# A change to a kernel

A Trainium2 kernel in raw Bass. Each change is traced through the code before it is run; then its result is given, and at the end why.

## The kernel

This version passes the check below. Parts that the changes do not touch are left out, as marked.

~~~python
from contextlib import ExitStack
import concourse.bass as bass
from concourse import mybir
F32 = mybir.dt.float32
F16 = mybir.dt.float16
BF16 = mybir.dt.bfloat16
I16 = mybir.dt.int16
I32 = mybir.dt.int32
ALU = mybir.AluOpType
ACT = mybir.ActivationFunctionType
AX = mybir.AxisListType
P = 128
# ... lines 13 to 16 left out
class Link:
    def __init__(self, eng, sem):
        self.eng, self.sem, self.base, self.k = eng, sem, 0, 0
    def loop(self, i, per):
        self.start, self.per = self.base + self.k, per
        self.base = self.start + i * per
        self.k = 0
    def end_loop(self, n):
        assert self.k == self.per, (self.k, self.per)
        self.base, self.k = self.start + n * self.per, 0
    def __call__(self, ins, wait=True):
        ins.then_inc(self.sem, 1)
        self.k += 1
        if wait:
            self.eng.wait_ge(self.sem, self.base + self.k)
def build(nc, x, src, dst, typ, wf, wb, wloop, bf, bb, bself, w1, att_src, att_dst, b1, out):
    N, D = x.shape
    H, F_HEAD = att_src.shape
    R = wf.shape[0]
    E = src.shape[0]
    NB = -(-N // P)
    HALF = 8
# ... lines 39 to 44 stand in the diff
    TQ = T // 16
    IT2 = T // 16
    ARENA = 85120 // 4
    WREG = max(R * 2 * D, NB * D, 2 * T * H)
    SB = 7
    assert NB % SB == 0
    OB = 8
    OG = (NB - 1) // OB
    FULL = E // P
    REST = E - FULL * P
    with ExitStack() as ctx:
        def sb(name, shape, dt):
            return ctx.enter_context(nc.sbuf_tensor(name, shape, dt))
        def sem(name):
            return ctx.enter_context(nc.semaphore(name))
        bank = [ctx.enter_context(nc.psum_tensor(f"bank{i}", [P, 512], F32)) for i in range(8)]
        iota_row = sb("iota_row", [P, T], F16)
        iota_part = sb("iota_part", [P, 1], F32)
        ident16 = sb("ident16", [P, P], F16)
        ident32 = sb("ident32", [P, P], F32)
# ... lines 65 to 70 stand in the diff
            size = {F32: 4, I32: 4, F16: 2, BF16: 2}[dt]
            n = 1
            for d in shape:
                n *= d
            words = -(-n * size // 4)
            assert at % 4 == 0 and at // 4 + words <= ARENA, (at, words)
            v = arena[:, at // 4:at // 4 + words]
            if dt != F32:
                v = v.bitcast(dt)
            v = v[:, 0:n]
            if len(shape) == 2:
                v = v.rearrange("p (a b) -> p a b", b=shape[1])
            if len(shape) == 3:
                v = v.rearrange("p (a b c) -> p a b c", b=shape[1], c=shape[2])
            return v, at + 4 * words
        col, at = carve(0, [3, TG * P], I32)
        sort_at = at
# ... lines 88 to 95 stand in the diff
        oloc, at = carve(at, [STEP, P], F16)
        oblk, at = carve(at, [STEP, NB], F16)
        olocT16, at = carve(at, [STEP, P], F16)
        olocT32, at = carve(at, [STEP, P], F32)
        oblkT_all, at = carve(at, [STEP, P], F16)
        oblkT = oblkT_all[0:64]
# ... lines 102 to 113 stand in the diff
        ckb, at = carve(at, [T], F32)
        sort_end = at
        accf, at = carve(0, [NB * (D + H)], F32)
        rows, at = carve(at, [16, D + H], F32)
        acc0 = accf[:, 0:NB * D]
        oh, at = carve(at, [16, P], F32)
        ohT, at = carve(at, [16, P], F32)
        segmax, at1 = carve(0, [TQ * P], F32)
        locT, at1 = carve(at1, [TQ * P], F16)
# ... lines 123 to 127 left out
        wrel = wreg[:, 0:R * 2 * D].rearrange("p (r c o) -> p r c o", c=2, o=D)
# ... lines 129 to 134 left out
        sblk = [sb(f"sblk{s}", [P, T], I16) for s in range(2)]
        deg = [sb(f"deg{s}", [P, NB], F32) for s in range(2)]
        inv = [sb(f"inv{s}", [P, NB], F32) for s in range(2)]
# ... lines 138 to 144 left out
        minus1 = sb("minus1", [P, 1], F32)
        xin = sb("xin", [P, D], F32)
        xh = sb("xh", [P, D], F32)
        hT = sb("hT", [P, 2, P], F32)
        stage = sb("stage", [P, 2, 4 * D], F32)
# ... lines 150 to 173 left out
        hTd = scratch("hTd", (NB * P, 2 * P))
# ... lines 175 to 184 left out
        dv = sem("dv")
        a_oh = sem("a_oh")
        a_used = sem("a_used")
# ... lines 188 to 190 left out
        s_oh = sem("s_oh")
        s_tr = sem("s_tr")
        s_trcopied = sem("s_trcopied")
        s_c = sem("s_c")
        s_h = sem("s_h")
        s_g = sem("s_g")
        s_eq = sem("s_eq")
        s_rk = sem("s_rk")
        s_pos = sem("s_pos")
        p_oh = sem("p_oh")
# ... lines 201 to 206 left out
        w_in = sem("w_in")
        wb_in = sem("wb_in")
# ... lines 209 to 218 left out
        hT_in = sem("hT_in")
        loop_psum = sem("loop_psum")
        self_ready = sem("self_ready")
        self_out = sem("self_out")
# ... lines 223 to 229 stand in the diff
        oh_ready = sem("oh_ready")
        agg_done = sem("agg_done")
        acc_free = sem("acc_free")
# ... lines 233 to 270 left out
        pace = sem("pace")
# ... lines 272 to 274 left out
        w_all = sem("w_all")
# ... lines 276 to 280 left out
        gathered = [sem(f"gathered{u}") for u in range(16)]
        stage_sem = [[sem(f"table_out{s}_{j}") for j in range(2)] for s in range(2)]
# ... lines 283 to 289 left out
        def _(sp):
# ... lines 291 to 310 left out
            sp.dma_start(wrel, wf.rearrange("r (c i) o -> i r c o", i=P)).then_inc(w_in, 16)
            def table_rows(s, it):
                rows_of = table[s].rearrange("(n r) d -> n (r d)", r=R)
                for j in range(4):
                    sp.wait_ge(rel_copied, 8 * (s * NB + it) + 2 * (j + 1))
                    sp.dma_start(rows_of[bass.ds(it * P, P), j * 4 * D:(j + 1) * 4 * D], stage[:, j % 2, :]).then_inc(stage_sem[s][j % 2], 16)
            with sp.Fori(0, NB) as it:
                sp.wait_ge(xin_used, it + 1)
                sp.dma_start(xin[:, :], xpad[bass.ds(it * P, P), :]).then_inc(xin_in, 16)
                sp.wait_ge(hT_ready, it + 1)
                sp.dma_start(hTd[bass.ds(it * P, P), :], hT[:, :, :].rearrange("p c n -> p (c n)")).then_inc(hT_out, 16)
# ... lines 322 to 337 stand in the diff
                sp.wait_ge(n_grow, it + 1)
                sp.dma_start(gtab[bass.ds(it * P, P), :], grow[:, 0:D + H]).then_inc(n_out, 16)
                sp.dma_start(stab[bass.ds(it * P, P), :], grow[:, D:D + H]).then_inc(n_out, 16)
# ... lines 341 to 350 left out
        def _(pool):
            link = Link(pool, consts)
            pool.iota(iota_row[:, :], pattern=[[1, T]], base=0, channel_multiplier=0, allow_small_or_imprecise_dtypes=True).then_inc(consts, 1)
            pool.iota(iota_part[:, :], pattern=[[0, 1]], base=0, channel_multiplier=1, allow_small_or_imprecise_dtypes=True).then_inc(consts, 1)
            link.base = 2
            link(pool.memset(ident16[:, :], 0.0))
            link(pool.affine_select(out=ident16[:, :], in_=ident16[:, :], compare_op=ALU.not_equal, fill=1.0, base=0, pattern=[[-1, P]], channel_multiplier=1))
# ... lines 358 to 368 stand in the diff
                    for h in range(2):
                        half = 2 * (k * IT2 + it) + h
                        pool.wait_ge(free, half + 1)
                        pool.sem_inc(pace, 1)
                        pool.tensor_copy(idxst[:, h, :], idx[:, bass.ds(it * 16 + h * HALF, HALF)]).then_inc(idx_copied, 1)
                        pool.wait_ge(idx_copied, half + 1)
                        pool.sem_inc(pace, 1)
# ... lines 376 to 381 stand in the diff
                    pool.wait_ge(stage_sem[s][q], 16 * (2 * NB + 1))
                gather(s, table[s], lambda u: rows[:, u, 0:D], sidx[s], rows_free)
            pool.wait_ge(n_out, 32 * NB + 32)
            pool.wait_ge(idx_ready, 1)
# ... lines 386 to 392 stand in the diff
                act.wait_ge(col_psum, n + 1)
                nc.scalar.copy(col[:, n // TG, (n % TG) * P:(n % TG + 1) * P], bank[n % 2][:, 0:P]).then_inc(col_taken, 1)
            act.wait_ge(var_ready, 1)
            nc.scalar.activation(rstd[:, :], mv[:, :, 1], ACT.Sqrt, bias=eps[:, 0:1]).then_inc(std_ready, 1)
            act.wait_ge(consts, NCONST)
            act.sem_inc(hT_out, 16)
# ... lines 399 to 432 stand in the diff
            with act.Fori(0, NB) as it:
                act.wait_ge(n_T, it + 1)
                nc.scalar.activation(hT[:, :, :], bank[0][:, 0:2 * P].rearrange("p (c n) -> p c n", n=P), ACT.Relu).then_inc(n_hT, 1)
                act.wait_ge(n_out, 32 * (it + 1))
                act.sem_inc(pace, 1)
                act.wait_ge(n_psum, it + 1)
                nc.scalar.copy(grow[:, :], bank[1][:, 0:D + 2 * H]).then_inc(n_grow, 1)
            with act.Fori(0, IT2) as it:
                for h in range(2):
                    for u in range(h * HALF, (h + 1) * HALF):
                        act.wait_ge(gathered[u], 16 * (2 * IT2 + it + 1))
# ... lines 444 to 459 left out
            with act.Fori(0, IT2) as it:
# ... lines 461 to 466 left out
                for h in range(2):
                    for u in range(h * HALF, (h + 1) * HALF):
                        act.wait_ge(gathered[u], 16 * (3 * IT2 + it + 1))
                    act.sem_inc(pace, 1)
                    nc.scalar.copy(rows[:, h * HALF:(h + 1) * HALF, D:D + H], score[:, h * HALF:(h + 1) * HALF, :]).then_inc(weights_in, 1)
        @block.tensor
        def _(pe):
            pe.wait_ge(consts, NCONST)
            pe.wait_ge(nat_ready, 1)
            for n in range(NG):
                if n >= 2:
# ... lines 478 to 483 stand in the diff
                if s:
                    pe.wait_ge(p_taken, s)
                nc.tensor.matmul(bank[6][:, 0:NB], zero16[:, 0:P], zero16[:, 0:NB], start=True, stop=False)
# ... lines 487 to 493 stand in the diff
                nc.tensor.matmul(bank[6][:, 0:NB], zero16[:, 0:P], zero16[:, 0:NB], start=False, stop=True).then_inc(a_done, 1)
# ... lines 495 to 563 stand in the diff
                        mm.then_inc(p_used, 1)
                for c in range(2):
# ... lines 566 to 584 stand in the diff
                    mm = nc.tensor.transpose(bank[0][:, c * P:(c + 1) * P], xh[:, c * P:(c + 1) * P], ident32[:, :])
                mm.then_inc(n_T, 1)
                pe.wait_ge(n_hT, it + 1)
                pe.wait_ge(n_used, it + 1)
                for c in range(2):
                    mm = nc.tensor.matmul(bank[1][:, 0:D + 2 * H], hT[:, c, :], w1x[:, c, :], start=(c == 0), stop=(c == 1))
                mm.then_inc(n_psum, 1)
            pe.wait_ge(gm_T, 1)
            nc.tensor.transpose(bank[2][0:H, 0:P], gmd[:, :], ident32[:, :]).then_inc(gm_mm, 1)
# ... lines 594 to 596 left out
            with pe.Fori(0, TQ) as q:
                pe.wait_ge(f_stage, q + 1)
                for j in range(2):
                    mm = nc.tensor.transpose(bank[0][:, j * P:(j + 1) * P], stg[:, j, :], ident32[:, :])
# ... lines 601 to 604 left out
            with pe.Fori(0, IT2) as it:
                for h in range(2):
                    pe.wait_ge(oh_ready, 16 * (2 * IT2 + it) + HALF * (h + 1))
                    for u in range(HALF):
                        mm = nc.tensor.matmul(bank[2 + h][:, u * H:(u + 1) * H], oh[:, h * HALF + u, :],
# ... lines 610 to 612 left out
            with pe.Fori(0, IT2) as it:
                for q in range(4):
# ... lines 615 to 617 left out
                    for u in range(4):
                        mm = nc.tensor.transpose(bank[q % 2][:, u * P:(u + 1) * P], oh[:, 4 * q + u, :], ident32[:, :])
                    mm.then_inc(l_T, 1)
                pe.wait_ge(l_ohT, 4 * it + 4)
                for u in range(16):
                    if u % HALF == 0:
                        blks = load_blocks(mybir.EngineType.PE, 0, it * 16 + u)
                    blk = blks[u % HALF]
                    mm = nc.tensor.matmul(bank[2][:, u * 2 * H:(u + 1) * 2 * H], ohT[:, u, :],
                                          tab2[:, bass.ds(blk * 2 * H, 2 * H)], start=True, stop=True)
                mm.then_inc(l_look, 1)
                for h in range(2):
# ... lines 630 to 636 stand in the diff
        @block.vector
        def _(dve):
            V = nc.vector
            link = Link(dve, dv)
            V.memset(nat[:, 1:3, :, :], 0).then_inc(dv, 1)
            link.base = 1
# ... lines 643 to 665 left out
            dve.wait_ge(w_all, 16 * 8)
            for c in range(2):
                for j in range(2):
                    link(V.tensor_tensor(xh[:, :], w1x[:, c, 0:D], att_rows[:, j, :], ALU.mult))
                    link(V.tensor_reduce(w1x[:, c, D + j * H:D + (j + 1) * H], xh[:, :].rearrange("p (h f) -> p h f", h=H), AX.X, ALU.add))
            dve.sem_inc(xin_used, 1)
            dve.sem_inc(self_out, 16)
            dve.wait_ge(consts, NCONST)
# ... lines 674 to 708 stand in the diff
                dve.wait_ge(b_tot, 2 * (s + 1))
                link(V.tensor_scalar(toti[:, :], bank[7][:, 0:NB], 127.0, None, ALU.add))
                link(V.tensor_scalar(toti[:, :], toti[:, :], 7, None, ALU.arith_shift_right))
                link(V.tensor_copy(tot[:, :], toti[:, :]))
# ... lines 713 to 743 stand in the diff
                            dve.sem_inc(xin_used, 1)
                            dve.wait_ge(loop_psum, it + 1)
                            V.scalar_tensor_tensor(selfst[:, :], bank[7][:, 0:D], 2.0, selfst[:, :], ALU.mult, ALU.add).then_inc(self_ready, 1)
                link.end_loop(ITS)
# ... lines 748 to 768 stand in the diff
                    link(V.tensor_scalar(sloc[s][:, cs], bank[c][:, 0:TH], -1.0, None, ALU.add))
                    link(V.tensor_copy(ckb[:, cs], bank[2 + c][:, 0:TH]))
                    link(V.scalar_tensor_tensor(sidx[s][:, cs], bank[4 + c][:, 0:TH], 1024.0, ckb[:, cs], ALU.mult, ALU.add))
                dve.sem_inc(p_taken, 1)
            for s in range(2):
                link(V.tensor_scalar(has[s][:, :], deg[s][:, :], 0.0, None, ALU.is_gt), wait=False)
                link(V.tensor_scalar(inv[s][:, :], deg[s][:, :], 1.0, None, ALU.max))
# ... lines 776 to 782 stand in the diff
            def blocks_of(s, t):
                return load_blocks(mybir.EngineType.DVE, s, t)
            dve.wait_ge(acc_in, 16)
            for s in range(2):
                with dve.Fori(0, IT2) as it:
                    for h in range(2):
                        dve.wait_ge(rows_free, 2 * (s * IT2 + it) + h + 1)
                        dve.sem_inc(pace, 1)
                        blks = blocks_of(s, it * 16 + h * HALF)
                        one_hots_ready(s, it, h)
                        for u in range(h * HALF, (h + 1) * HALF):
                            blk = blks[u % HALF]
# ... lines 795 to 803 stand in the diff
                for s in range(2):
                    a = acc0[:, bass.ds(b * D, D)]
                    link(V.scalar_tensor_tensor(a, bias_rows[:, 1 + s, :], has[s][:, bass.ds(b, 1)], a, ALU.mult, ALU.add))
            link.end_loop(NB)
# ... lines 808 to 877 left out
            with dve.Fori(0, IT2) as it:
# ... lines 879 to 889 left out
                def message(u):
                    dve.wait_ge(gathered[u], 16 * (3 * IT2 + it + 1))
                    r = rows[:, u, 0:D].rearrange("p (h f) -> p h f", h=H)
                    V.tensor_tensor(r, r, score[:, u, :].unsqueeze(2).to_broadcast([P, H, F_HEAD]), ALU.mult).then_inc(msg_ready, 1)
                def add(u, blk):
# ... lines 895 to 901 stand in the diff
                    for u in range(h * HALF, (h + 1) * HALF):
                        message(u)
                        if u % HALF >= 2:
                            add(u - 2, blks[u % HALF - 2])
# ... lines 906 to 912 stand in the diff
            link(V.reciprocal(rden[:, :, :], rden[:, :, :]))
            dve.wait_ge(x1_in, 16)
            groups = [(g * OB, OB) for g in range(OG)] + [(NB - 1, 1)]
            for b0, n in groups:
                for b in range(b0, b0 + n):
                    r = af[:, b, 0:D].rearrange("p (h f) -> p h f", h=H)
                    link(V.tensor_tensor(r, r, rden[:, b, :].unsqueeze(2).to_broadcast([P, H, F_HEAD]), ALU.mult), wait=False)
                    link(V.tensor_tensor(x_all[:, b, :], x_all[:, b, :], bias_rows[:, 3, :], ALU.add))
# ... lines 921 to 938 left out
~~~

## The check

Each version is built for the chip and then run in the instruction-level simulator with its race detector on. The run must end, and the outputs must be finite and agree with the reference within bounds. A version can fail by a data race, a semaphore race, a deadlock, NaN or inf, wrong values, a read of memory that it has not written, or a refusal by the build. The simulator fills memory that was never written with NaN and refuses most reads of bytes that still belong to an earlier tile. The race detector takes semaphore waits and drains, with what follows from them, as order. Queue order serves between TensorE's matmuls and transposes, except in the row-tile case below; on another engine it does not order a compute instruction's write after an earlier compute instruction's read, whatever the distance. It also counts as data races, when nothing orders them, two engines on one PSUM bank and 32-partition quadrant, reads included; two matmuls from different row tiles of one tiling mode into one bank and quadrant; and two Pool instructions in which different Q7 cores both read or both write the same 16 partitions, the cores being counted from each operand's start partition. A wait on an engine's compute instruction covers its earlier compute instructions. Most reads of SBUF or PSUM bytes last written under another tensor's name are refused, padding included.

## Change 1, to the kernel above

~~~diff
--- before.py
+++ after.py
@@ -39,6 +39,8 @@
     STEP = 2 * HALF
     ET = -(-E // (P * STEP)) * STEP
     ITS = ET // STEP
+    EC = ET + STEP
+    STEPS = 2 * ITS + 2
     TG = -(-ET // P)
     T = -(-(E // P + NB) // 16) * 16
     TH = T // 2
@@ -65,6 +67,7 @@
         before16 = sb("before16", [P, P], F16)
         above32 = sb("above32", [P, P], F32)
         ones32 = sb("ones32", [P, P], F32)
+        ones16 = sb("ones16", [P, P], F16)
         zero16 = sb("zero16", [P, 512], F16)
         arena = sb("arena", [P, ARENA], F32)
         def carve(at, shape, dt):
@@ -88,8 +91,8 @@
         nat, at = carve(at, [3, TG, P], I32)
         natf, at = carve(at, [3, TG, P], F32)
         at = sort_at
-        keyloc, at = carve(at, [ET], F32)
-        keyblk, at = carve(at, [ET], F32)
+        keyloc, at = carve(at, [EC], F32)
+        keyblk, at = carve(at, [EC], F32)
         pay, at = carve(at, [3, ET], F32)
         tmpi, at = carve(at, [2, ET], I32)
         posf, at = carve(at, [ET], F32)
@@ -102,12 +105,13 @@
         hist, at = carve(at, [STEP, NB], F32)
         gsel, at = carve(at, [HALF, NB], F32)
         gs, at = carve(at, [HALF], F32)
-        rk, at = carve(at, [STEP], F32)
-        junk, at = carve(at, [P], F16)
+        equal, at = carve(at, [HALF, P], F16)
+        blkT, at = carve(at, [T], F16)
         cnt, at = carve(at, [NB], F32)
         tot, at = carve(at, [NB], F32)
         toti, at = carve(at, [NB], I32)
         tend, at = carve(at, [NB], F32)
+        tendT, at = carve(at, [1], F32)
         ohi, at = carve(at, [4, T], F16)
         olo, at = carve(at, [4, 3 * P], F16)
         olo = olo.rearrange("p a (k e) -> p a k e", e=P)
@@ -223,7 +227,13 @@
         self_stored = sem("self_stored")
         rel_psum = sem("rel_psum")
         rel_copied = sem("rel_copied")
-        node_mm_done = sem("node_mm_done")
+        tend_ready = sem("tend_ready")
+        tend_psum = sem("tend_psum")
+        tend_cmp = sem("tend_cmp")
+        blk_psum = sem("blk_psum")
+        blk_taken = sem("blk_taken")
+        s_wide = sem("s_wide")
+        s_rank = sem("s_rank")
         acc_in = sem("acc_in")
         idx_copied = sem("idx_copied")
         rows_free = sem("rows_free")
@@ -322,16 +332,16 @@
                 sp.wait_ge(self_ready, it + 1)
                 sp.dma_start(xself[bass.ds(it * P, P), :], selfst[:, :]).then_inc(self_out, 16)
                 table_rows(0, it)
-            sp.wait_ge(node_mm_done, NB)
+            sp.wait_ge(rel_psum, 8 * NB)
             sp.dma_start(wrel, wb.rearrange("r (c i) o -> i r c o", i=P)).then_inc(wb_in, 16)
             sp.wait_ge(hT_out, 16 * (NB + 1))
-            with sp.Fori(0, NB) as it:
-                sp.wait_ge(node_mm_done, NB + it)
-                sp.dma_start(hT[:, :, :].rearrange("p c n -> p (c n)"), hTd[bass.ds(it * P, P), :]).then_inc(hT_in, 16)
-                table_rows(1, it)
             sp.wait_ge(p_taken, 2)
             sp.wait_ge(self_out, 16 * (NB + 1))
             sp.dma_start(acc0.rearrange("p (b d) -> p b d", d=D), xself.rearrange("(b p) d -> p b d", p=P)).then_inc(acc_in, 16)
+            with sp.Fori(0, NB) as it:
+                sp.wait_ge(rel_psum, 8 * (NB + it))
+                sp.dma_start(hT[:, :, :].rearrange("p c n -> p (c n)"), hTd[bass.ds(it * P, P), :]).then_inc(hT_in, 16)
+                table_rows(1, it)
             sp.wait_ge(x1_ready, 1)
             sp.dma_start(x1d.rearrange("(b p) d -> p b d", p=P), acc0.rearrange("p (b d) -> p b d", d=D)).then_inc(x1_out, 16)
             with sp.Fori(0, NB) as it:
@@ -358,11 +368,12 @@
             link(pool.memset(ident32[:, :], 0.0))
             link(pool.affine_select(out=ident32[:, :], in_=ident32[:, :], compare_op=ALU.not_equal, fill=1.0, base=0, pattern=[[-1, P]], channel_multiplier=1))
             link(pool.memset(before16[:, :], 0.0))
-            link(pool.affine_select(out=before16[:, :], in_=before16[:, :], compare_op=ALU.is_gt, fill=-1.0, base=0, pattern=[[-1, P]], channel_multiplier=1))
+            link(pool.affine_select(out=before16[:, :], in_=before16[:, :], compare_op=ALU.is_gt, fill=-1.0, base=0, pattern=[[1, P]], channel_multiplier=-1))
             link(pool.memset(above32[:, :], 1.0))
             link(pool.affine_select(out=above32[:, :], in_=above32[:, :], compare_op=ALU.is_gt, fill=0.0, base=0, pattern=[[1, P]], channel_multiplier=-1))
             link(pool.memset(ones32[:, :], 1.0))
             link(pool.memset(zero16[:, :], 0.0))
+            link(pool.memset(ones16[:, :], 1.0))
             link(pool.memset(oblkT[:, :, :], 0.0))
             def gather(k, from_table, to, idx, free):
                 with pool.Fori(0, IT2) as it:
@@ -376,6 +387,16 @@
                         for u in range(HALF):
                             pool.indirect_dma_start(to(h * HALF + u), None, from_table,
                                                     bass.IndirectOffsetOnAxis(idxst[:, h, u:u + 1], 0)).then_inc(gathered[h * HALF + u], 16)
+            for s in range(2):
+                def widen(n, h):
+                    pool.wait_ge(s_trcopied, 2 * (s * (STEPS - 1) + n) + 1)
+                    pool.sem_inc(pace, 1)
+                    hs = slice(h * HALF, (h + 1) * HALF)
+                    pool.tensor_copy(olocT32[:, hs, :], olocT16[:, hs, :]).then_inc(s_wide, 1)
+                widen(0, 0)
+                with pool.Fori(0, ITS) as it:
+                    widen(2 * it + 1, 1)
+                    widen(2 * it + 2, 0)
             pool.wait_ge(p_taken, 2)
             for s in range(2):
                 for q in range(2):
@@ -386,7 +407,7 @@
             gather(2, stab, lambda u: ast[:, u, :], sidx[0], rows_free)
             pool.wait_ge(b_stage, TQ)
             gather(3, gtab, lambda u: rows[:, u, :], sidx[0], rows_free)
-        NCONST = 13
+        NCONST = 14
         @block.scalar
         def _(act):
             for n in range(NG):
@@ -399,34 +420,40 @@
             for s in range(2):
                 for q in range(2):
                     act.sem_inc(stage_sem[s][q], 16)
+            def relation_rows(s, it, groups, b0):
+                for g in groups:
+                    n = 8 * (s * NB + it) + g
+                    if g % 2 == 0:
+                        act.wait_ge(stage_sem[s][g // 2 % 2], 16 * (2 * it + g // 4 + 1))
+                        act.sem_inc(pace, 1)
+                    act.wait_ge(rel_psum, n + 1)
+                    nc.scalar.copy(stage[:, g // 2 % 2, (g % 2) * 2 * D:(g % 2 + 1) * 2 * D], bank[b0 + g % 2][:, :]).then_inc(rel_copied, 1)
             for s in range(2):
-                def relation_rows(it, groups):
-                    for g in groups:
-                        n = 8 * (s * NB + it) + g
-                        if g % 2 == 0:
-                            act.wait_ge(stage_sem[s][g // 2 % 2], 16 * (2 * it + g // 4 + 1))
-                            act.sem_inc(pace, 1)
-                        act.wait_ge(rel_psum, n + 1)
-                        nc.scalar.copy(stage[:, g // 2 % 2, (g % 2) * 2 * D:(g % 2 + 1) * 2 * D], bank[6 + g % 2][:, :]).then_inc(rel_copied, 1)
+                def turned(n, h):
+                    hs = slice(h * HALF, (h + 1) * HALF)
+                    act.wait_ge(s_tr, s * (STEPS - 1) + n + 1)
+                    nc.scalar.copy(olocT16[:, hs, :], bank[0][:, :].bitcast(F16).rearrange("p (t e) -> p t e", e=P)).then_inc(s_trcopied, 1)
+                    nc.scalar.copy(oblkT[0:NB, hs, :], bank[1][0:NB, :].bitcast(F16).rearrange("p (t e) -> p t e", e=P)).then_inc(s_trcopied, 1)
+                if s:
+                    act.wait_ge(s_wide, STEPS - 1)
+                turned(0, 0)
                 with act.Fori(0, ITS) as it:
                     for h in range(2):
-                        step = 2 * (s * ITS + it) + h
-                        hs = slice(h * HALF, (h + 1) * HALF)
-                        act.wait_ge(s_tr, step + 1)
-                        t16 = bank[0][:, :].bitcast(F16).rearrange("p (t e) -> p t e", e=P)
-                        nc.scalar.copy(olocT16[:, hs, :], t16).then_inc(s_trcopied, 1)
-                        nc.scalar.copy(olocT32[:, hs, :], t16).then_inc(s_trcopied, 1)
-                        nc.scalar.copy(oblkT[0:NB, hs, :], bank[1][0:NB, :].bitcast(F16).rearrange("p (t e) -> p t e", e=P)).then_inc(s_trcopied, 1)
+                        n = 2 * it + h + 1
+                        act.wait_ge(s_eq, s * 2 * ITS + n)
+                        act.wait_ge(s_rank, s * 2 * ITS + n)
+                        for c in range(2):
+                            nc.scalar.activation(equal[:, 4 * c:4 * c + 4, :], bank[4 + c][:, :].rearrange("p (t e) -> p t e", e=P), ACT.Relu,
+                                                 bias=minus1[:, 0:1]).then_inc(s_rk, 1)
+                        turned(n, (h + 1) % 2)
                         if h == 0 and s == 0:
                             act.wait_ge(hT_out, 16 * (it + 1))
                             act.wait_ge(xT_psum, it + 1)
                             nc.scalar.activation(hT[:, :, :], bank[6][:, 0:2 * P].rearrange("p (c n) -> p c n", n=P), ACT.Relu).then_inc(hT_ready, 1)
-                        act.wait_ge(s_eq, step + 1)
-                        for u in range(HALF):
-                            nc.scalar.activation(junk, bank[4 + u // 4][:, (u % 4) * P:(u % 4 + 1) * P], ACT.Relu, bias=minus1[:, 0:1],
-                                                 accum_out=rk[:, h * HALF + u:h * HALF + u + 1]).then_inc(s_rk, 1)
-                            act.wait_ge(s_rk, step * HALF + u + 1)
-                        relation_rows(it, range(4 * h, 4 * h + 4))
+                        if s == 0:
+                            relation_rows(0, it, range(4 * h, 4 * h + 4), 6)
+            with act.Fori(0, NB) as it:
+                relation_rows(1, it, range(8), 0)
             act.wait_ge(var_ready, 2)
             nc.scalar.activation(rstd[:, :], mv[:, :, 1], ACT.Sqrt, bias=eps[:, 0:1]).then_inc(std_ready, 1)
             act.sem_inc(n_out, 32)
@@ -478,6 +505,14 @@
                     pe.wait_ge(col_taken, n - 1)
                 nc.tensor.transpose(bank[n % 2][:, 0:P], natf[:, n // TG, n % TG, :], ident32[:, :]).then_inc(col_psum, 1)
             pe.wait_ge(col_taken, NG)
+            def relations(s, it, groups, b0):
+                for g in groups:
+                    n = 8 * (s * NB + it) + g
+                    if g > 1 or s == 1:
+                        pe.wait_ge(rel_copied, n - 1)
+                    for c in range(2):
+                        mm = nc.tensor.matmul(bank[b0 + g % 2][:, :], hT[:, c, :], wrel[:, 2 * g:2 * g + 2, c, :], start=(c == 0), stop=(c == 1))
+                    mm.then_inc(rel_psum, 1)
             pe.sem_inc(a_used, 2)
             pe.sem_inc(p_used, 4)
             for s in range(2):
@@ -487,7 +522,7 @@
                 with pe.Fori(0, ITS) as it:
                     for h in range(2):
                         step = 2 * (s * ITS + it) + h
-                        pe.wait_ge(a_oh, step + 1)
+                        pe.wait_ge(a_oh, (HALF + 1) * (step + 1))
                         for u in range(h * HALF, h * HALF + HALF):
                             mm = nc.tensor.matmul(bank[6][:, 0:NB], oloc[:, u, :], oblk[:, u, :], start=False, stop=False)
                         mm.then_inc(a_used, 1)
@@ -495,69 +530,74 @@
                 pe.wait_ge(b_cnt, s + 1)
                 nc.tensor.matmul(bank[7][:, 0:NB], ones32[:, :], cnt[:, :], start=True, stop=True).then_inc(b_tot, 1)
                 nc.tensor.matmul(bank[7][:, 64:64 + NB], above32[:, :], cnt[:, :], start=True, stop=True).then_inc(b_tot, 1)
-                pe.wait_ge(w_in if s == 0 else wb_in, 16)
-                pe.wait_ge(w_all, 16 * 8)
-                def relations(it, groups):
-                    for g in groups:
-                        n = 8 * (s * NB + it) + g
-                        if g > 1:
-                            pe.wait_ge(rel_copied, n - 1)
-                        for c in range(2):
-                            mm = nc.tensor.matmul(bank[6 + g % 2][:, :], hT[:, c, :], wrel[:, 2 * g:2 * g + 2, c, :], start=(c == 0), stop=(c == 1))
-                        mm.then_inc(rel_psum, 1)
+                pe.wait_ge(tend_ready, s + 1)
+                nc.tensor.transpose(bank[4][0:NB, 0:P], tend[:, :], ident32[:, :]).then_inc(tend_psum, 1)
+                pe.wait_ge(tend_cmp, s + 1)
+                for c in range(2):
+                    mm = nc.tensor.matmul(bank[4 + c][:, 0:TH], ones16[0:NB - 1, :], blkT[0:NB - 1, c * TH:(c + 1) * TH], start=True, stop=True)
+                mm.then_inc(blk_psum, 1)
+                pe.wait_ge(blk_taken, 2 * (s + 1))
+                def turn(n, h):
+                    pe.wait_ge(s_oh, (HALF + 1) * (s * STEPS + n + 1))
+                    t16 = bank[0][:, :].bitcast(F16).rearrange("p (t e) -> p t e", e=P)
+                    b16 = bank[1][:, :].bitcast(F16).rearrange("p (t e) -> p t e", e=P)
+                    for u in range(HALF):
+                        nc.tensor.transpose(t16[:, u, :], oloc[:, h * HALF + u, :], ident16[:, :])
+                        mm = nc.tensor.transpose(b16[0:NB, u, :], oblk[:, h * HALF + u, :], ident16[:, :])
+                    mm.then_inc(s_tr, 1)
+                    for u in range(HALF):
+                        mm = nc.tensor.matmul(bank[2][:, u * NB:(u + 1) * NB], oloc[:, h * HALF + u, :], oblk[:, h * HALF + u, :], start=True, stop=True)
+                    mm.then_inc(s_c, 1)
+                turn(0, 0)
+                if s == 0:
+                    pe.wait_ge(w_in, 16)
+                    pe.wait_ge(w_all, 16 * 8)
+                    pe.sem_inc(s_rank, 1)
                 with pe.Fori(0, ITS) as it:
                     for h in range(2):
-                        step = 2 * (s * ITS + it) + h
-                        us = range(h * HALF, h * HALF + HALF)
-                        pe.wait_ge(s_oh, step + 1)
-                        t16 = bank[0][:, :].bitcast(F16).rearrange("p (t e) -> p t e", e=P)
-                        b16 = bank[1][:, :].bitcast(F16).rearrange("p (t e) -> p t e", e=P)
-                        for u in us:
-                            nc.tensor.transpose(t16[:, u % HALF, :], oloc[:, u, :], ident16[:, :])
-                            mm = nc.tensor.transpose(b16[0:NB, u % HALF, :], oblk[:, u, :], ident16[:, :])
-                        mm.then_inc(s_tr, 1)
-                        for u in us:
-                            q = u % HALF
-                            mm = nc.tensor.matmul(bank[2][:, q * NB:(q + 1) * NB], oloc[:, u, :], oblk[:, u, :], start=True, stop=True)
-                        mm.then_inc(s_c, 1)
+                        n = 2 * it + h + 1
+                        pe.wait_ge(s_trcopied, 2 * (s * (STEPS - 1) + n))
+                        for u in range(HALF):
+                            o = bank[4 + u // 4][:, (u % 4) * P:(u % 4 + 1) * P]
+                            q = h * HALF + u
+                            nc.tensor.matmul(o, olocT16[:, q, :], olocT16[:, q, :], start=True, stop=False)
+                            nc.tensor.matmul(o, oblkT[:, q, :], oblkT[:, q, :], start=False, stop=False)
+                            mm = nc.tensor.matmul(o, ident16[:, :], before16[:, :], start=False, stop=True)
+                        mm.then_inc(s_eq, 1)
+                        pe.wait_ge(s_h, HALF * (s * (STEPS - 1) + n))
+                        turn(n, (h + 1) % 2)
                         if h == 0 and s == 0:
                             pe.wait_ge(xh_ready, it + 1)
                             for c in range(2):
                                 mm = nc.tensor.transpose(bank[6][:, c * P:(c + 1) * P], xh[:, c * P:(c + 1) * P], ident32[:, :])
                             mm.then_inc(xT_psum, 1)
-                        pe.wait_ge(s_trcopied, 3 * (step + 1))
-                        for u in us:
-                            q = u % HALF
-                            o = bank[4 + q // 4][:, (q % 4) * P:(q % 4 + 1) * P]
-                            nc.tensor.matmul(o, olocT16[:, u, :], olocT16[:, u, :], start=True, stop=False)
-                            nc.tensor.matmul(o, oblkT[:, u, :], oblkT[:, u, :], start=False, stop=False)
-                            mm = nc.tensor.matmul(o, ident16[:, :], before16[:, :], start=False, stop=True)
-                        mm.then_inc(s_eq, 1)
-                        pe.wait_ge(s_h, (step + 1) * HALF)
-                        for u in us:
-                            q = u % HALF
-                            mm = nc.tensor.matmul(bank[3][:, q * NB:(q + 1) * NB], olocT32[:, u, :], hist[:, u, :], start=True, stop=True)
+                        pe.wait_ge(s_wide, s * (STEPS - 1) + n)
+                        for u in range(HALF):
+                            q = h * HALF + u
+                            nc.tensor.matmul(bank[3][:, u * NB:(u + 1) * NB], olocT32[:, q, :], hist[:, q, :], start=True, stop=True)
+                        pe.wait_ge(s_rk, 2 * (s * 2 * ITS + n))
+                        for u in range(HALF):
+                            c = HALF * NB + u
+                            mm = nc.tensor.matmul(bank[3][:, c:c + 1], equal[:, u, :], ones16[:, 0:1], start=True, stop=True)
                         mm.then_inc(s_g, 1)
+                        pe.sem_inc(s_rank, 1)
                         if h == 0 and s == 0:
                             pe.wait_ge(hT_ready, it + 1)
                             for c in range(2):
                                 mm = nc.tensor.matmul(bank[7][:, 0:D], hT[:, c, :], wl[:, c, :], start=(c == 0), stop=(c == 1))
                             mm.then_inc(loop_psum, 1)
                             pe.wait_ge(self_ready, it + 1)
-                        if h == 0 and s == 1:
-                            pe.wait_ge(hT_in, 16 * (it + 1))
-                        relations(it, range(4 * h, 4 * h + 4))
-                        if h == 1:
-                            pe.wait_ge(rel_copied, 8 * (s * NB + it) + 8)
-                            pe.sem_inc(node_mm_done, 1)
-                        pe.wait_ge(s_rk, (step + 1) * HALF)
+                        if s == 0:
+                            relations(0, it, range(4 * h, 4 * h + 4), 6)
+                            if h == 1:
+                                pe.wait_ge(rel_copied, 8 * (it + 1))
                 pe.wait_ge(s_pos, s + 1)
                 for c in range(2):
                     for k in range(3):
                         nc.tensor.matmul(bank[2 * k + c][:, 0:TH], zero16[:, 0:P], zero16[:, 0:TH], start=True, stop=False)
                 with pe.Fori(0, ET // 4) as it:
                     for u in range(4):
-                        pe.wait_ge(p_oh, 4 * (s * (ET // 4) + it) + u + 1)
+                        pe.wait_ge(p_oh, 4 * (4 * (s * (ET // 4) + it) + u + 1))
                         for k in range(3):
                             for c in range(2):
                                 mm = nc.tensor.matmul(bank[2 * k + c][:, 0:TH], olo[:, u, k, :], ohi[:, u, c * TH:(c + 1) * TH], start=False, stop=False)
@@ -566,19 +606,26 @@
                     for k in range(3):
                         mm = nc.tensor.matmul(bank[2 * k + c][:, 0:TH], zero16[:, 0:P], zero16[:, 0:TH], start=False, stop=True)
                 mm.then_inc(p_done, 1)
-            def sum_tiles(k):
-                with pe.Fori(0, IT2) as it:
-                    for h in range(2):
-                        half = 2 * (k * IT2 + it) + h
-                        for u in range(h * HALF, (h + 1) * HALF):
-                            pe.wait_ge(oh_ready, HALF * half + u % HALF + 1)
-                            pe.wait_ge(gathered[u], 16 * (k * IT2 + it + 1))
-                            pe.wait_ge(acc_free, 16 * (k * IT2 + it) + u + 1)
-                            nc.tensor.matmul(bank[u % 8][:, 0:D], oh[:, u, :], rows[:, u, 0:D], start=True, stop=True).then_inc(agg_done, 1)
-                        pe.wait_ge(agg_done, 16 * (k * IT2 + it) + (h + 1) * HALF)
-                        pe.sem_inc(rows_free, 1)
-            for k in range(2):
-                sum_tiles(k)
+            def sum_tiles(k, it, nodes):
+                for h in range(2):
+                    half = 2 * (k * IT2 + it) + h
+                    for u in range(h * HALF, (h + 1) * HALF):
+                        pe.wait_ge(oh_ready, HALF * half + u % HALF + 1)
+                        pe.wait_ge(gathered[u], 16 * (k * IT2 + it + 1))
+                        pe.wait_ge(acc_free, 16 * (k * IT2 + it) + u + 1)
+                        nc.tensor.matmul(bank[4 + u % 4][:, 0:D], oh[:, u, :], rows[:, u, 0:D], start=True, stop=True).then_inc(agg_done, 1)
+                        if nodes and u % 2:
+                            relations(1, it, [u // 2], 0)
+                    pe.wait_ge(agg_done, 16 * (k * IT2 + it) + (h + 1) * HALF)
+                    pe.sem_inc(rows_free, 1)
+            pe.wait_ge(wb_in, 16)
+            with pe.Fori(0, NB) as it:
+                pe.wait_ge(hT_in, 16 * (it + 1))
+                sum_tiles(0, it, True)
+            with pe.Fori(NB, IT2) as it:
+                sum_tiles(0, it, False)
+            with pe.Fori(0, IT2) as it:
+                sum_tiles(1, it, False)
             with pe.Fori(0, NB) as it:
                 pe.wait_ge(n_xh, it + 1)
                 for c in range(2):
@@ -630,7 +677,7 @@
                     for u in range(h * HALF, (h + 1) * HALF):
                         pe.wait_ge(msg_ready, 16 * it + u + 1)
                         pe.wait_ge(weights_in, 2 * it + h + 1)
-                        pe.wait_ge(acc_free, 16 * (2 * IT2 + it) + u + 1 - 4)
+                        pe.wait_ge(acc_free, 16 * (2 * IT2 + it) + u + 1)
                         nc.tensor.matmul(bank[4 + u % 4][:, 0:D + H], oh[:, u, :], rows[:, u, :], start=True, stop=True).then_inc(agg_done, 1)
                     pe.wait_ge(agg_done, 16 * (2 * IT2 + it) + (h + 1) * HALF)
                     pe.sem_inc(rows_free, 1)
@@ -674,35 +721,34 @@
             dve.wait_ge(col_taken, NG)
             for s in range(2):
                 key, other = (col[:, s, 0:ET], col[:, 1 - s, 0:ET])
+                link(V.memset(keyblk[:, ET:EC], -1.0), wait=False)
+                link(V.memset(keyloc[:, ET:EC], 0.0), wait=False)
                 ty = col[:, 2, 0:ET]
                 link(V.tensor_scalar(tmpi[:, 0, :], key, 7, None, ALU.arith_shift_right), wait=False)
                 link(V.tensor_scalar(tmpi[:, 1, :], key, 127, None, ALU.bitwise_and))
-                link(V.tensor_copy(keyblk[:, :], tmpi[:, 0, :]), wait=False)
-                link(V.tensor_copy(keyloc[:, :], tmpi[:, 1, :]))
+                link(V.tensor_copy(keyblk[:, 0:ET], tmpi[:, 0, :]), wait=False)
+                link(V.tensor_copy(keyloc[:, 0:ET], tmpi[:, 1, :]))
                 link(V.tensor_scalar(posf[:, :], key, 0.0, None, ALU.is_ge))
-                link(V.scalar_tensor_tensor(pay[:, 0, :], keyloc[:, :], 1.0, posf[:, :], ALU.add, ALU.mult))
+                link(V.scalar_tensor_tensor(pay[:, 0, :], keyloc[:, 0:ET], 1.0, posf[:, :], ALU.add, ALU.mult))
                 link(V.scalar_tensor_tensor(pay[:, 1, :], other, 16.0, ty, ALU.mult, ALU.add))
                 link(V.tensor_tensor(tmpi[:, 0, :], pay[:, 1, :], posf[:, :], ALU.mult))
                 link(V.tensor_scalar(tmpi[:, 1, :], tmpi[:, 0, :], 1023, None, ALU.bitwise_and))
                 link(V.tensor_copy(pay[:, 1, :], tmpi[:, 1, :]))
                 link(V.tensor_scalar(tmpi[:, 1, :], tmpi[:, 0, :], 10, None, ALU.arith_shift_right))
                 link(V.tensor_copy(pay[:, 2, :], tmpi[:, 1, :]))
-                def one_hots(it, h, per_link):
-                    q = h * HALF
-                    for u in range(q, q + HALF):
-                        V.tensor_scalar(oloc[:, u, :], iota_row[:, 0:P], keyloc[:, bass.ds(it * STEP + u, 1)], None, ALU.is_equal).then_inc(dv, 1)
-                        link.k += 1
-                    kb = keyblk[:, bass.ds(it * STEP + q, HALF)].unsqueeze(2).to_broadcast([P, HALF, NB])
+                def local_one_hots(t, h, done):
+                    for u in range(HALF):
+                        V.tensor_scalar(oloc[:, h * HALF + u, :], iota_row[:, 0:P], keyloc[:, bass.ds(t + u, 1)], None, ALU.is_equal).then_inc(done, 1)
+                def block_one_hots(t, h, done):
+                    kb = keyblk[:, bass.ds(t, HALF)].unsqueeze(2).to_broadcast([P, HALF, NB])
                     ib = iota_row[:, 0:NB].unsqueeze(1).to_broadcast([P, HALF, NB])
-                    return V.tensor_tensor(oblk[:, q:q + HALF, :], ib, kb, ALU.is_equal)
+                    V.tensor_tensor(oblk[:, h * HALF:(h + 1) * HALF, :], ib, kb, ALU.is_equal).then_inc(done, 1)
                 with dve.Fori(0, ITS) as it:
-                    link.loop(it, 2 * HALF + 2)
                     for h in range(2):
-                        step = 2 * (s * ITS + it) + h
-                        dve.wait_ge(a_used, step + 1)
-                        link(one_hots(it, h, None))
-                        dve.sem_inc(a_oh, 1)
-                link.end_loop(ITS)
+                        dve.wait_ge(a_used, 2 * (s * ITS + it) + h + 1)
+                        dve.sem_inc(pace, 1)
+                        local_one_hots(it * STEP + h * HALF, h, a_oh)
+                        block_one_hots(it * STEP + h * HALF, h, a_oh)
                 dve.wait_ge(a_done, s + 1)
                 link(V.tensor_copy(cnt[:, :], bank[6][:, 0:NB]))
                 V.tensor_copy(deg[s][:, :], cnt[:, :]).then_inc(b_cnt, 1)
@@ -713,31 +759,39 @@
                 link(V.tensor_tensor_scan(tend[:, :], tot[:, :], tot[:, :], 0.0, ALU.add, ALU.bypass))
                 link(V.tensor_tensor(tot[:, :], tend[:, :], tot[:, :], ALU.subtract))
                 link(V.scalar_tensor_tensor(hist[:, 0, :], tot[:, :], 128.0, bank[7][:, 64:64 + NB], ALU.mult, ALU.add))
-                link(V.memset(ckb[:, :], 0.0))
-                for b in range(NB - 1):
-                    link(V.scalar_tensor_tensor(ckb[:, :], iota_row[:, :], tend[:, b:b + 1], ckb[:, :], ALU.is_ge, ALU.add))
-                link(V.tensor_copy(sblk[s][:, :], ckb[:, :]))
-                PER = 2 * (HALF + 1 + 3) + (1 if s == 0 else 0)
+                dve.sem_inc(tend_ready, 1)
+                dve.wait_ge(tend_psum, s + 1)
+                link(V.tensor_copy(tendT[0:NB, :], bank[4][0:NB, 0:1]))
+                V.tensor_scalar(blkT[0:NB, :], iota_row[0:NB, :], tendT[0:NB, 0:1], None, ALU.is_ge).then_inc(tend_cmp, 1)
+                dve.wait_ge(blk_psum, s + 1)
+                for c in range(2):
+                    V.tensor_copy(sblk[s][:, c * TH:(c + 1) * TH], bank[4 + c][:, 0:TH]).then_inc(blk_taken, 1)
+                def count_on(n, h, first=False):
+                    for u in range(HALF):
+                        q = h * HALF + u
+                        if u or not first:
+                            dve.wait_ge(s_h, HALF * (s * (STEPS - 1) + n) + u)
+                        V.tensor_tensor(hist[:, (q + 1) % STEP, :], hist[:, q, :], bank[2][:, u * NB:(u + 1) * NB], ALU.add).then_inc(s_h, 1)
+                for n in range(2):
+                    local_one_hots(n * HALF, n, s_oh)
+                    block_one_hots(n * HALF, n, s_oh)
+                dve.wait_ge(s_c, s * (STEPS - 1) + 1)
+                count_on(0, 0, first=s == 0)
                 with dve.Fori(0, ITS) as it:
-                    link.loop(it, PER)
+                    link.loop(it, 2 * 3 + (1 if s == 0 else 0))
                     if s == 0:
                         dve.wait_ge(xin_in, 16 * (it + 1))
                         V.tensor_scalar(xh[:, :], xin[:, :], mv2[:, bass.ds(2 * it, 1)], rstd[:, bass.ds(it, 1)], ALU.subtract, ALU.mult).then_inc(xh_ready, 1)
                     for h in range(2):
-                        step = 2 * (s * ITS + it) + h
-                        q = h * HALF
-                        link(one_hots(it, h, None))
-                        dve.sem_inc(s_oh, 1)
-                        dve.wait_ge(s_c, step + 1)
-                        for u in range(HALF):
-                            n = q + u
-                            V.tensor_tensor(hist[:, (n + 1) % STEP, :], hist[:, n, :], bank[2][:, u * NB:(u + 1) * NB], ALU.add).then_inc(s_h, 1)
-                            dve.wait_ge(s_h, step * HALF + u + 1)
-                        dve.wait_ge(s_g, step + 1)
-                        link(V.tensor_tensor(gsel[:, :, :], bank[3][:, 0:HALF * NB].rearrange("p (t b) -> p t b", b=NB), oblk[:, q:q + HALF, :], ALU.mult))
+                        n = 2 * it + h + 1
+                        local_one_hots(it * STEP + (h + 2) * HALF, h, s_oh)
+                        dve.wait_ge(s_g, s * 2 * ITS + n)
+                        link(V.tensor_tensor(gsel[:, :, :], bank[3][:, 0:HALF * NB].rearrange("p (t b) -> p t b", b=NB), oblk[:, h * HALF:(h + 1) * HALF, :], ALU.mult))
+                        block_one_hots(it * STEP + (h + 2) * HALF, h, s_oh)
                         link(V.tensor_reduce(gs[:, :], gsel[:, :, :], AX.X, ALU.add))
-                        dve.wait_ge(s_rk, (step + 1) * HALF)
-                        link(V.tensor_tensor(posf[:, bass.ds(it * STEP + q, HALF)], gs[:, :], rk[:, q:q + HALF], ALU.add))
+                        link(V.tensor_tensor(posf[:, bass.ds(it * STEP + h * HALF, HALF)], gs[:, :], bank[3][:, HALF * NB:HALF * (NB + 1)], ALU.add))
+                        dve.wait_ge(s_c, s * (STEPS - 1) + n + 1)
+                        count_on(n, (h + 1) % 2)
                         if h == 0 and s == 0:
                             dve.wait_ge(self_out, 16 * (it + 1))
                             link(V.tensor_tensor(selfst[:, :], xin[:, :], bias_rows[:, 0, :], ALU.add))
@@ -748,21 +802,18 @@
                 link(V.tensor_copy(tmpi[:, 0, :], posf[:, :]))
                 link(V.tensor_scalar(tmpi[:, 1, :], tmpi[:, 0, :], 7, None, ALU.arith_shift_right), wait=False)
                 link(V.tensor_copy(posf[:, :], tmpi[:, 0, :]))
-                link(V.tensor_copy(keyblk[:, :], tmpi[:, 1, :]), wait=False)
+                link(V.tensor_copy(keyblk[:, 0:ET], tmpi[:, 1, :]), wait=False)
                 link(V.tensor_scalar(tmpi[:, 0, :], tmpi[:, 0, :], 127, None, ALU.bitwise_and))
-                link(V.tensor_copy(keyloc[:, :], tmpi[:, 0, :]))
+                link(V.tensor_copy(keyloc[:, 0:ET], tmpi[:, 0, :]))
                 dve.sem_inc(s_pos, 1)
                 with dve.Fori(0, ET // 4) as it:
                     for u in range(4):
                         dve.wait_ge(p_used, 4 * (s * (ET // 4) + it) + u + 1)
                         t = bass.ds(it * 4 + u, 1)
-                        V.tensor_scalar(ohi[:, u, :], iota_row[:, :], keyblk[:, t], None, ALU.is_equal).then_inc(dv, 1)
+                        dve.sem_inc(pace, 1)
+                        V.tensor_scalar(ohi[:, u, :], iota_row[:, :], keyblk[:, t], None, ALU.is_equal).then_inc(p_oh, 1)
                         for k in range(3):
-                            V.tensor_scalar(olo[:, u, k, :], iota_row[:, 0:P], keyloc[:, t], pay[:, k, t], ALU.is_equal, ALU.mult).then_inc(dv, 1)
-                        n = 16 * it + 4 * u + 4
-                        dve.wait_ge(dv, link.base + link.k + n)
-                        dve.sem_inc(p_oh, 1)
-                link.base += 4 * ET
+                            V.tensor_scalar(olo[:, u, k, :], iota_row[:, 0:P], keyloc[:, t], pay[:, k, t], ALU.is_equal, ALU.mult).then_inc(p_oh, 1)
                 dve.wait_ge(p_done, s + 1)
                 for c in range(2):
                     cs = slice(c * TH, (c + 1) * TH)
@@ -776,7 +827,7 @@
                 link(V.reciprocal(inv[s][:, :], inv[s][:, :]))
                 link(V.tensor_tensor(inv[s][:, :], inv[s][:, :], has[s][:, :], ALU.mult))
             dve.sem_inc(rows_free, 2)
-            dve.sem_inc(acc_free, 8)
+            dve.sem_inc(acc_free, 4)
             def one_hots_ready(s, it, h):
                 for u in range(h * HALF, (h + 1) * HALF):
                     V.tensor_scalar(oh[:, u, :], iota_row[:, 0:P], sloc[s][:, bass.ds(it * 16 + u, 1)], None, ALU.is_equal).then_inc(oh_ready, 1)
@@ -795,9 +846,9 @@
                             a = acc0[:, bass.ds(blk * D, D)]
                             tg = 16 * (s * IT2 + it) + u
                             dve.wait_ge(agg_done, tg + 1)
-                            dve.wait_ge(acc_free, 8 + tg)
-                            V.scalar_tensor_tensor(a, bank[u % 8][:, 0:D], inv[s][:, bass.ds(blk, 1)], a, ALU.mult, ALU.add).then_inc(acc_free, 1)
-            dve.wait_ge(acc_free, 8 + 2 * T)
+                            dve.wait_ge(acc_free, 4 + tg)
+                            V.scalar_tensor_tensor(a, bank[4 + u % 4][:, 0:D], inv[s][:, bass.ds(blk, 1)], a, ALU.mult, ALU.add).then_inc(acc_free, 1)
+            dve.wait_ge(acc_free, 4 + 2 * T)
             acc3 = acc0.rearrange("p (b d) -> p b d", d=D)
             with dve.Fori(0, NB) as b:
                 link.loop(b, 2)
@@ -895,7 +946,7 @@
                     a = accf[:, bass.ds(blk * (D + H), D + H)]
                     tg = 16 * (2 * IT2 + it) + u
                     dve.wait_ge(agg_done, tg + 1)
-                    dve.wait_ge(acc_free, 8 + tg)
+                    dve.wait_ge(acc_free, 4 + tg)
                     V.tensor_tensor(a, a, bank[4 + u % 4][:, 0:D + H], ALU.add).then_inc(acc_free, 1)
                 for h in range(2):
                     blks = blocks_of(0, it * 16 + h * HALF)
@@ -906,7 +957,7 @@
                     add(u - 1, blks[HALF - 2])
                     add(u, blks[HALF - 1])
             link.end_loop(IT2)
-            dve.wait_ge(acc_free, 8 + 3 * T)
+            dve.wait_ge(acc_free, 4 + 3 * T)
             dve.sem_inc(fin_start, 1)
             af = accf.rearrange("p (b d) -> p b d", d=D + H)
             link(V.tensor_scalar(rden[:, :, :], af[:, :, D:D + H], TINY, None, ALU.max))
~~~

### Trace

1. The hunks, in order.
 - EC and STEPS are added.
 - `ones16` is a new [P,P] F16 tensor.
 - keyloc and keyblk widen to EC.
 - rk and junk give way to `equal`, `blkT` and `tendT`.
 - node_mm_done goes. tend_ready, tend_psum, tend_cmp, blk_psum, blk_taken, s_wide and s_rank come.
 - SP: the second relation loop moves after the acc0 load and paces on rel_psum.
 - Pool: `before16` is flipped, a memset of ones16 is added, and `widen` writes olocT32.
 - NCONST goes from 13 to 14.
 - ACT: `turned` fills olocT16 and oblkT from banks 0 and 1, `equal` comes from banks 4 and 5, and relation_rows of s=1 leaves the sort.
 - PE: block lookup by matmul in banks 4 and 5, `turn` runs one step ahead, ranks go to bank 3, and relations of s=1 move into sum_tiles on banks 0 and 1.
 - PE sum banks go from 8 to 4, and the acc_free offset goes from 8 to 4.
 - DVE: one-hots run ahead, `count_on` is added, the scatter one-hots count on p_oh, and sblk is copied from PSUM.

2. Constants. One Pool link is added (`link(pool.memset(ones16[:, :], 1.0))`), so 14 agrees. `NB % SB == 0` with SB=7, the group list that ends at (NB-1, 1), and oblkT's 64 partitions give NB=49. The ranks then sit in bank 3, columns 392 to 399, below 512.

3. Does the flipped mask rank correctly? The new select keeps 0 where n-m>0 and fills -1 elsewhere. Bank 4 or 5 holds same-loc + same-block + before[m,n]. Relu with bias -1 gives 1 only when m<n and both match. `nc.tensor.matmul(bank[3][:, c:c + 1], equal[:, u, :], ones16[:, 0:1]` sums over m, so partition n receives the number of earlier equals. The orientation is right. The activation's bias is an existing [P,1] operand.

4. Block lookup. tend is the same on every partition, so column 0 of the transpose in bank[4][0:49] holds tend_b. The matmul over 48 partitions of `blkT` sums [t >= tend_b], which is what the removed loop computed. For s=0 the chain tend_ready 1, tend_psum 1, link, tend_cmp 1, blk_psum 1, blk_taken 2 has no cycle. For s=1 bank 4 was last read by DVE before p_taken, and PE has `pe.wait_ge(p_taken, s)`.

5. One-hots ahead. Step n=2it+h+1 writes half h for t=it*STEP+(h+2)*HALF; the last read ends at ET+16=EC. The tail is filled by `V.memset(keyblk[:, ET:EC], -1.0)` and the keyloc memset, so it is never-written nowhere and gives zero block rows. s_oh receives 9 per group and 9*STEPS per s. PE's `(HALF + 1) * (s * STEPS + n + 1)` matches for n=0 (9 at s=0) and for n=2*ITS. The overwrite of oloc[h] follows count_on(n-1), which stands behind s_c for turn n-1.

6. Semaphore s_h: count_on(0) with first=True skips one wait, then 1..7; eight per step. At s=1 the first wait is 8*(2*ITS+1), exactly what s=0 delivered. PE's wait at step n, 8*(s*(STEPS-1)+n), protects bank 2 from turn(n) and bank 3 from the next ranks, since count_on(n-1) follows the posf read.

7. `pe.sem_inc(s_rank, 1)` follows the rank matmuls with no wait between. The Trainium skill's PSUM page says a sequencer instruction is not a completion signal. Is `equal` then overwritten too soon? ACT also has `act.wait_ge(s_eq, s * 2 * ITS + n)`, attached to a later matmul of the same queue, and matmuls complete in program order. That wait covers the earlier reads of `equal`.

8. olocT16, half reused at turned(n): the reads by eq(n-1) are covered by s_eq at n. The Pool read in widen(n-2) is covered through PE's s_wide wait in step n-1, which precedes turn(n) and its s_tr. olocT32's reuse in widen(n) follows s_trcopied of turned(n), hence step n-1's matmuls, which precede turn(n) on PE.

9. Banks 0 and 1: who waits for ACT's reads of them? In steady state, PE at step n waits `2 * (s * (STEPS - 1) + n)` on s_trcopied. That counts turned(0) to turned(n-1), two each. Step n then issues turn(n). The last step, n=2*ITS, issues turn(2*ITS, 0), whose copies, among PE's steps of the same pass, only a step 2*ITS+1 would wait for, and no such step exists.

10. What closes the last turn at s=0? PE then runs relations and `pe.wait_ge(rel_copied, 8 * (it + 1))`. ACT's rel_copied copies come after turned(n) in its order, and a wait on an engine's compute instruction covers its earlier compute instructions. So the permute matmuls on bank 0 are ordered after the copies at s=0.

11. At s=1 the line stands under `if s == 0:`. After turn(2*ITS, 0), PE waits s_wide at (2*ITS+1)+2*ITS, which covers widen up to index 2*ITS-1 of this s and not the last. It waits s_rk, whose activations precede turned(2*ITS) on ACT. Then comes `pe.wait_ge(s_pos, s + 1)`.

12. Does s_pos bring in ACT? DVE in the last trip waits s_g, s_c and s_h. s_g and s_c are PE's, s_h is its own. The tail up to `dve.sem_inc(s_pos, 1)` is links only. No wait on s_trcopied or s_wide appears on that path.

13. So at s=1 PE issues `nc.tensor.matmul(bank[2 * k + c][:, 0:TH], zero16[:, 0:P], ...)` with k=0, c=0 and 1. This writes banks 0 and 1 on all quadrants. ACT's `nc.scalar.copy(olocT16[:, hs, :], bank[0]...)` and the oblkT copy from bank 1 of turned(2*ITS) are unordered against it. In likely timing ACT finishes first, but no semaphore says so. The old code waited `3 * (step + 1)` on s_trcopied in every step, so nothing dangled there.

14. The same dangling work continues: Pool's last widen and ACT's last writes to olocT16 and oblkT lie in the arena. SP's acc0 load waits p_taken 2 and self_out only, and neither includes that ACT work. Whether those arena bytes overlap depends on sizes that are not printed.

15. The remaining places. The acc_free offset of 4 with four banks: tile tg waits tg+1, which needs 4+(tg-3) increments, i.e. the add of tile tg-4; right. In sum_tiles `relations(1, it, [u // 2], 0)` runs g=0..7 on banks 0 and 1, and the first rel_copied wait is 8*NB-1, already met. The reload of hT waits rel_psum 8*(NB+it). PE matmul reads of wrel end before SP's rel_psum 8*NB. No cycle is seen. The arena total cannot be formed because E is not printed.

16. Weighing: arithmetic, counts and order hold in the traced places except one. The missing wait on turned(2*ITS) at s=1 is there on every schedule as an unordered pair, since a detector goes by semaphores and not by timing. The forecast is a data race on PSUM bank 0 or 1 between ACT's last transposed copy and PE's zeroing matmul.

Verdict before the run: it fails with a data race (chance of passing: 12 in 100).

### Result

The version failed with a data race.

~~~text
PsumBankConflict: PSUM bank conflict (core 0): PE WRITE(bank0) and the earlier Activation READ(bank0) both use PSUM bank 0, partitions 0-31, and nothing orders them: the earlier instruction is Activation instruction #1250 and engine PE is only synchronized with Activation instructions through #1249.
Prior Instruction I-840 : ACT TensorCopy wait:S[s_tr]>=R[Activation_tmp_837] out=[dt.float16@arena_set+20816:[[42560, 128], [1, 1024]]] in=[dt.float16@bank0_set:[[1024, 128], [1, 1024]]]  update:S[s_trcopied]++1
Current Instruction I-1730 :  PE Matmult wait:S[s_pos]>=2 out=[dt.float32@bank0_set:[[512, 128], [1, 416]]] in=[dt.float16@zero16_set:[[512, 128], [1, 416]], dt.float16@zero16_set:[[512, 128], [1, 128]]] start_tensor_calc=True stop_tensor_calc=False tile_size=(128, 128) tile_position=(0, 0) 
~~~

## Trying a fix

Steps 9 to 13 found it: I-840, the bank 0 copy of `turned(2*ITS, 0)` at s=1 (Activation #1250), is unordered against I-1730, PE's zeroing matmul behind `s_pos` >= 2. PE must wait for the full `s_trcopied` count; step 14's last `widen` needs `s_wide` likewise before the arena is reused.

~~~diff
--- before.py
+++ after.py
@@ -592,4 +592,6 @@
                             if h == 1:
                                 pe.wait_ge(rel_copied, 8 * (it + 1))
+                pe.wait_ge(s_trcopied, 2 * (s + 1) * (STEPS - 1))
+                pe.wait_ge(s_wide, (s + 1) * (STEPS - 1))
                 pe.wait_ge(s_pos, s + 1)
                 for c in range(2):
~~~

Each s makes STEPS - 1 calls of `turned` and `widen`, so the counts are reached exactly, and neither producer needs anything PE does later. The waits order both last copies before banks 0 and 1 are zeroed and, through `p_done` and `p_taken`, the last ACT and Pool arena accesses before the acc0 load. No space is added. The remaining risk is a hidden second fault in the moved relations of s=1, whose traced orders hold. Chance of passing: 84 in 100.

The patched version passed the check.

The run confirms that the counts are reached and no hidden fault shows; the patched version was not run on a chip. The patch cures both faults. At `s == 0` both waits add nothing needed: `rel_copied` covers the copies and ACT's `s_wide` wait the last widen. At `s == 1` the `s_wide` wait gives up an overlap of the last widen with the scatter matmuls. Neither wait was tested alone.

## Why change 1 failed

The deciding rule, that two engines on one PSUM bank and quadrant need an order, reads included, stands in the check. Before the change each step waited `3 * (step + 1)` on `s_trcopied` for its own turn. The second fault was found by reading, and no run reported it. It falls under the plain rule for SBUF: a DMA must not overwrite bytes that another engine may still read or write.

The Trainium skill's PSUM page says an actual overlap raises `PSUM_COLLISION`. On a chip the DVE tail likely lets ACT finish first, and this last turn's copies feed no later matmul; harm is unclear, not run.

The trace in hindsight. The forecast was right, by the real cause: steps 9 to 13 decided it, above all 11 and 12. The bank 1 copy was likewise unordered; the message does not name it.

Step 14: "waits p_taken 2 and self_out only" is false: `sp.wait_ge(rel_psum, 8 * NB)` and `sp.wait_ge(hT_out, 16 * (NB + 1))` precede too, though none covers the last turn or widen.

Step 14 left the overlap to unseen sizes. With NB=49 and 2*D=512, acc0 fills 49*256*4 = 50176 arena bytes. The message's offset 20816, in bytes or in halves (41632), puts olocT16 inside, and olocT32, 4096 bytes on, begins inside. So step 16's "except one" should be two. The patched version closes the second through `p_done` and `p_taken`: PE's `s_trcopied` wait covers ACT's writes, its `s_wide` wait the last widen.

To carry over. When a loop is turned into a pipeline that issues one step ahead, check at its exit, for each pass, which wait covers the last step's reads and writes of PSUM and of buffers that are reused, since the in-loop wait may cover only the earlier ones.
